# A change to a kernel

A Trainium2 kernel in raw Bass. Each change is traced through the code before it is run; then its result is given, and at the end why.

## The inputs

From the reference program:

~~~python
kernel_name = 'mk_perceiver_d2_seqx_r2_dd84e4'
~~~

The reference program's inputs, by name, type and shape:

~~~text
x: float32 [1, 512, 512]
ctx_1024: float32 [1, 8192, 512]
pos_BxS2: int32 [1, 8192]
mask_Bx1xSxS2_ik1: int32 [1, 1, 512, 8192]
L0_xattn_Wv: float32 [32, 32]
L0_xattn_Wk: float32 [32, 32]
L0_xattn_Wq: float32 [32, 32]
L0_xattn_Wo: float32 [512, 512]
L0_xattn_bo: float32 [512]
L0_attn_in_proj_w: float32 [512, 2048]
L0_attn_conv_w: float32 [1024, 4]
L0_attn_conv_b: float32 [1024]
L0_attn_x_proj_w: float32 [1024, 64]
L0_attn_dt_proj_w: float32 [32, 1024]
L0_attn_dt_proj_b: float32 [1024]
L0_attn_A_log: float32 [1024, 16]
L0_attn_D: float32 [1024]
L0_attn_out_proj_w: float32 [1024, 512]
L0_attn_ln_g: float32 [512]
L0_attn_ln_b: float32 [512]
L0_ffn_gate_w: float32 [8, 512]
L0_ffn_gate_bias: float32 [8]
L0_ffn_Wu: float32 [8, 2048, 512]
L0_ffn_bu: float32 [8, 2048]
L0_ffn_Wd: float32 [8, 512, 2048]
L0_ffn_bd: float32 [8, 512]
L0_ffn_sWu: float32 [2048, 512]
L0_ffn_sbu: float32 [2048]
L0_ffn_sWd: float32 [512, 2048]
L0_ffn_sbd: float32 [512]
L1_xattn_Wq: float32 [512, 512]
L1_xattn_Wk: float32 [512, 512]
L1_xattn_Wv: float32 [512, 512]
L1_xattn_Wo: float32 [512, 512]
L1_xattn_bo: float32 [512]
L1_attn_slope_rate: float32 [8, 1, 1]
L1_attn_qkvu_w: float32 [2048, 512]
L1_attn_qkvu_b: float32 [2048]
L1_attn_out_w: float32 [512, 512]
L1_attn_out_b: float32 [512]
L1_attn_theta: float32 [8, 1, 64]
L1_ffn_w_qkv: float32 [512, 1536]
L1_ffn_w_o: float32 [512, 512]
L1_ffn_g1: float32 [512]
L1_ffn_b1: float32 [512]
L1_ffn_wg: float32 [512, 8]
L1_ffn_w1: float32 [8, 512, 2048]
L1_ffn_bb1: float32 [8, 2048]
L1_ffn_w2: float32 [8, 2048, 512]
L1_ffn_bb2: float32 [8, 512]
L1_ffn_g2: float32 [512]
L1_ffn_b2: float32 [512]
~~~

## The kernel

This version passes the check below. Parts that the changes do not touch are left out, as marked.

~~~python
from contextlib import ExitStack
import concourse.bass as bass
from concourse import mybir
F32 = mybir.dt.float32
F32R = mybir.dt.float32r
BF16 = mybir.dt.bfloat16
F8 = mybir.dt.float8e4
I32 = mybir.dt.int32
ALU = mybir.AluOpType
ACT = mybir.ActivationFunctionType
AXIS_X = mybir.AxisListType.X
P = 128
T = 512
D = 512
S2 = 8192
TT = T // P
DT = D // P
H = 16
DH = D // H
E = 8
FF = 2048
BIG = 2.0 ** 67
NEG_BIG = -BIG
# ... lines 24 to 28 left out
QROWS = 3 * DH
NCH = H * NKC
DIN = 1024
NST = 16
DTR = 32
GT = DIN // P
NH = 4
# ... lines 36 to 38 left out
NU = FF // (FU * P)
# ... lines 40 to 44 left out
        self.ctx = ctx
# ... lines 46 to 51 left out
        self.xnT = self.sbuf(ctx, "xnT", [P, DT, T], F32)
        self.psum = ctx.enter_context(nc.psum_tensor("psum", [P, 8, 512], F32))
    def bank(self, n):
        return self.psum[:, n, :]
    def sbuf(self, ctx, name, shape, dt):
        self.ntmp += 1
        return ctx.enter_context(self.nc.sbuf_tensor(f"{name}_{self.ntmp}", shape, dt))
    def sem(self, name, keep=False):
        self.ntmp += 1
        s = self.nc.alloc_semaphore(name=f"{name}_{self.ntmp}")
        if not keep:
            self.live.append(s)
        return s
    def clear_old(self, e):
        for s in self.old:
            e.sem_clear(s)
        self.cleared, self.old = self.old, []
    def block_over(self):
        for s in self.cleared:
            self.nc.release_semaphore(s)
        self.cleared, self.old, self.live = [], self.live, []
    def dram(self, name, shape):
        return self.nc.dram_tensor(name, shape, F32, kind="Internal").ap()
def matmuls(e, out, terms, start=True, stop=True):
    ins = None
    for n, (lhsT, rhs) in enumerate(terms):
        ins = e.matmul(out, lhsT, rhs, start=start and n == 0, stop=stop and n == len(terms) - 1)
    return ins
# ... lines 80 to 85 left out
        def _(e):
            e.dma_start(k.x[:], k.i["x"].rearrange("o (i p) d -> p (o i) d", p=P)).then_inc(s_x, 16)
            e.wait_ge(s_x, 16)
            k.clear_old(e)
        @block.gpsimd
        def _(e):
            e.memset(k.ident[:], 0.0).then_inc(s_zero, 1)
            e.memset(k.ident_big[:], 0.0).then_inc(s_zero, 1)
            e.memset(k.ones[:], 1.0)
            e.wait_ge(s_zero, 2)
            e.affine_select(out=k.ident[:], in_=k.ident[:], compare_op=ALU.not_equal, fill=1.0, base=0,
                            pattern=[[-1, P]], channel_multiplier=1)
            e.affine_select(out=k.ident_big[:], in_=k.ident_big[:], compare_op=ALU.not_equal, fill=BIG, base=0,
                            pattern=[[-1, P]], channel_multiplier=1)
# ... lines 100 to 113 left out
        self.s_xT = k.sem("s_ln_xT")
    def dve_variance(self, v, src):
        for i in range(TT):
            v.bn_stats(self.stats[:, i, :], src[:, i, :]).then_inc(self.s_stats, 1)
        for i in range(TT):
            v.wait_ge(self.s_stats, i + 1)
            v.bn_aggr(self.mv[:, i, :], self.stats[:, i, :]).then_inc(self.s_stats, 1)
        v.wait_ge(self.s_stats, 2 * TT)
        v.tensor_scalar(self.rstd[:], self.mv[:, :, 1], 1e-5, None, ALU.add).then_inc(self.s_var, 1)
    def act_root(self, a):
        a.wait_ge(self.s_var, 1)
        a.activation(self.rstd[:], self.rstd[:], ACT.Sqrt).then_inc(self.s_root, 1)
    def dve_rows(self, v, dst, src):
        v.wait_ge(self.s_root, 1)
        v.reciprocal(self.rstd[:], self.rstd[:]).then_inc(self.s_rec, 1)
        v.wait_ge(self.s_rec, 1)
        for i in range(TT):
            v.tensor_scalar(dst[:, i, :], src[:, i, :], self.mv[:, i, 0:1], self.rstd[:, i:i + 1], ALU.subtract,
                            ALU.mult).then_inc(self.s_rows, 1)
# ... lines 133 to 143 left out
    def pe_turn(self, p, src):
        p.wait_ge(self.s_rows, TT)
        for c in range(DT):
            if c >= 2:
                p.wait_ge(self.s_xT, c - 1)
            for i in range(TT):
                ins = p.transpose(self.k.bank(c % 2)[:, i * P:(i + 1) * P], src[:, i, c * P:(c + 1) * P],
                                  self.k.ident[:])
            ins.then_inc(self.s_turned, 1)
    def dve_turned(self, v, dst, gain=None):
        for c in range(DT):
            v.wait_ge(self.s_turned, c + 1)
            if gain is None:
                v.tensor_copy(dst[:, c, :], self.k.bank(c % 2)).then_inc(self.s_xT, 1)
            else:
                v.tensor_scalar(dst[:, c, :], self.k.bank(c % 2), gain[:, 0, c:c + 1], gain[:, 1, c:c + 1],
                                ALU.mult, ALU.add).then_inc(self.s_xT, 1)
# ... lines 161 to 165 left out
    k.k0 = [k.dram(f"k0_{n}", [D, S2]) for n in ("hi", "lo")]
    k.k1 = [k.dram(f"k1_{n}", [D, S2]) for n in ("hi", "lo")]
    k.v1 = k.dram("v1_heads", [H, P, KT * DH])
# ... lines 169 to 176 left out
        norm = Norm(k, ctx)
# ... lines 178 to 187 left out
        s_vmm, s_vcp = k.sem("s_v_mm"), k.sem("s_v_copied")
# ... lines 189 to 192 left out
        k0 = [t.rearrange("(k p) n -> p k n", p=P) for t in k.k0]
        k1 = [t.rearrange("(k p) n -> p k n", p=P) for t in k.k1]
        v1 = k.v1.rearrange("h p n -> p h n")
# ... lines 196 to 277 left out
            def _(e):
                e.memset(m4, 0.0).then_inc(s_clear, 1)
                kept.pool(e, norm)
# ... lines 281 to 302 left out
                def split(s):
                    b = s % 2
                    e.wait_ge(s_raw[b], 16 * (s // 2 + 1))
                    if s >= 2:
                        e.wait_ge(s_vmm, VT * (s - 1))
                        e.wait_ge(s_k0[b], 32 * (s // 2))
                    e.tensor_copy(cx[b][0][:], raw[b][:]).then_inc(s_cxhi, 1)
                    e.wait_ge(s_cxhi, s + 1)
                    e.tensor_tensor(cx[b][1][:], raw[b][:], cx[b][0][:].bitcast(F32), ALU.subtract).then_inc(s_cxlo, 1)
# ... lines 312 to 339 left out
PAIRS = KT // 2
# ... lines 341 to 357 left out
        self.bank, self.user_before = {}, {}
# ... lines 359 to 375 left out
        self.bank[user], self.user_before[user] = n, self.user[n]
# ... lines 377 to 400 left out
        self.k, self.bias, self.rows = k, bias, rows
# ... lines 402 to 420 left out
        at = self.parts.start
        self.part = [prob[:, at + 2 * n:at + 2 * n + 2, :, :].rearrange("p n a t -> p (n a) t").bitcast(F32R) for n in range(2)]
        self.s_mm, self.s_hi, self.s_lo = k.sem("s_q_mm"), k.sem("s_q_hi"), k.sem("s_q_lo")
# ... lines 424 to 433 left out
        rows = slice(h * DH, (h + 1) * DH)
        for g, part in enumerate((0, 1, 0)):
# ... lines 436 to 470 left out
        self.xn = prob[:, 8:10, :, :].rearrange("p n a t -> p (n a) t")
        self.norm = Norm(k, ctx)
# ... lines 473 to 484 left out
        ins = e.matmul(self.k.bank(self.banks[c]), self.wq[:, d, c * P:(c + 1) * P], self.k.xnT[:, d, :], start=d == 0,
                       stop=d == DT - 1)
# ... lines 487 to 531 left out
    q_stack = [k.sbuf(ctx, "q_stack", [QROWS + 2, T], F32R) for _ in range(n_q)]
# ... lines 533 to 550 left out
    s_top, s_topT, s_mhi, s_mlo = k.sem("s_top"), k.sem("s_top_turned"), k.sem("s_m_hi"), k.sem("s_m_lo")
    s_score, s_exp, s_wave = k.sem("s_score"), k.sem("s_exp"), k.sem("s_wave")
# ... lines 553 to 556 left out
    s_osb, s_head, s_att, s_rec = k.sem("s_o_sb"), k.sem("s_head_out"), k.sem("s_att"), k.sem("s_den_rec")
# ... lines 558 to 571 left out
        kind, n = banks.user_before[kind, n]
# ... lines 573 to 1022 left out
        xn = k.sbuf(ctx, "xn", [P, TT, D], F32)
# ... lines 1024 to 1028 left out
        first, second = Norm(k, ctx), Norm(k, ctx)
        s_w = [k.sem("s_in_proj") for _ in range(DT)]
# ... lines 1031 to 1039 left out
            def _(e):
                for c in range(DT):
                    e.dma_start(w[:, c, :], k.i["L0_attn_in_proj_w"][c * P:(c + 1) * P, :]).then_inc(s_w[c], 16)
                e.dma_start(col[:, 0, :], k.i["L0_attn_ln_gC"]).then_inc(s_c, 16)
                e.dma_start(col[:, 1, :], k.i["L0_attn_ln_bC"]).then_inc(s_c, 16)
                e.dma_start(cw[:], k.i["L0_attn_conv_w"].rearrange("(k p) n -> p k n", p=P)).then_inc(s_c, 16)
                e.dma_start(cb[:], k.i["L0_attn_conv_bC"]).then_inc(s_c, 16)
                for dst, src in ((w_steps.xp, k.i["L0_attn_x_proj_w"].rearrange("(k p) n -> p k n", p=P)),
                                 (w_steps.dtw, k.i["L0_attn_dt_proj_w"]), (w_steps.dtb, k.i["L0_attn_dt_proj_bC"]),
                                 (w_steps.dcol, k.i["L0_attn_DC"]),
                                 (w_steps.a, k.i["L0_attn_A_log"].rearrange("(k p) n -> p k n", p=P))):
                    e.dma_start(dst[:], src).then_inc(s_steps, 16)
                k.clear_old(e)
                e.wait_ge(s_steps, 80)
            @block.gpsimd
            def _(e):
                for c in range(DT - 1):
                    e.wait_ge(s_whi, c + 1)
                    e.tensor_tensor(w_part[1][:, c, :], w[:, c, :], w_part[0][:, c, :].bitcast(F32), ALU.subtract
                                    ).then_inc(s_wlo, 1)
                for b in range(3):
                    e.memset(up[b][:, 0:PAD], 0.0).then_inc(s_pad, 1)
# ... lines 1062 to 1149 left out
    rows = DTR + 2 * NST
# ... lines 1151 to 1187 left out
            def _(e):
                e.wait_ge(s_dbc, 1)
                e.dma_start(bc_rows.rearrange("(n t) -> n t", t=T), dbc[DTR:, :]).then_inc(s_rows, 16)
                e.wait_ge(s_rows, 16)
                for g in range(per):
                    for n, done in enumerate((s_b, s_c)):
                        at = (n * NST + g * NH) * T
                        e.dma_start(spread[n][:, g * NH:(g + 1) * NH, :].rearrange("p n t -> p (n t)"),
                                    bc_rows[at:at + NH * T].partition_broadcast(P)).then_inc(done[g], 16)
                e.dma_start(k.xnT[:], out_w[:, 0:DT, :]).then_inc(s_half, 16)
                k.clear_old(e)
# ... lines 1199 to 1312 left out
def l0_scan(k):
# ... lines 1314 to 1316 left out
    with ExitStack() as outer:
# ... lines 1318 to 1323 left out
        with ExitStack() as ctx:
            w = k.sbuf(ctx, "out_proj", [P, GT - DT, D], F32)
            s_w, s_mm, s_x = k.sem("s_out_w"), k.sem("s_out_mm"), k.sem("s_x_added")
            with nc.Block() as block:
                @block.sync
                def _(e):
                    e.dma_start(w[:], out_w[:, DT:, :]).then_inc(s_w, 16)
                    k.clear_old(e)
                @block.tensor
                def _(e):
                    e.wait_ge(s_half, 16)
                    e.wait_ge(s_w, 16)
                    for i in range(TT):
                        rows = slice(i * P, (i + 1) * P)
                        matmuls(e, k.bank(i), [(zs[:, c, rows], k.xnT[:, c, :]) for c in range(DT)] +
                                [(zs[:, c, rows], w[:, c - DT, :]) for c in range(DT, GT)]).then_inc(s_mm, 1)
                @block.vector
                def _(e):
                    for i in range(TT):
                        e.wait_ge(s_mm, i + 1)
                        e.tensor_tensor(k.x[:, i, :], k.x[:, i, :], k.bank(i), ALU.add).then_inc(s_x, 1)
# ... lines 1345 to 1347 left out
GRP = 4
# ... lines 1349 to 1361 left out
ORDER = chunk_order()
# ... lines 1363 to 1369 left out
class Router:
# ... lines 1371 to 1373 left out
        self.before = k.sbuf(tmp, "before", [P, E, E], F32)
# ... lines 1375 to 1386 left out
        self.first = k.sbuf(tmp, "spill_first", [P, E], F32)
        self.spread = k.sbuf(tmp, "spread", [P, E, E], F32)
        self.at = k.sbuf(tmp, "slot_of_expert", [P, TT, E], F32)
# ... lines 1390 to 1401 left out
    def pool(self, g):
# ... lines 1403 to 1409 left out
        g.affine_select(out=self.before[:], in_=self.before[:], compare_op=ALU.is_gt, fill=0.0, base=0,
                        pattern=[[1, E], [-1, E]], channel_multiplier=0).then_inc(self.s_const, 1)
        g.affine_select(out=self.tri[:], in_=self.tri[:], compare_op=ALU.is_gt, fill=0.0, base=0,
                        pattern=[[1, P]], channel_multiplier=-1).then_inc(self.s_const, 1)
# ... lines 1414 to 1457 left out
        rows = [P, TT, E]
# ... lines 1459 to 1498 left out
        sel, st, n, rows = self.sel, self.s_step, self.steps, [P, TT, E]
# ... lines 1500 to 1553 left out
        self.k, self.cols, self.down_b = k, cols, down_b
        self.up = k.dram(f"up_bias_{k.ntmp}", [2, E, FF])
        self.down = k.dram(f"down_bias_{k.ntmp}", [2, E, D])
        self.part = [k.sbuf(tmp, f"up_bias_{n}", [P, P], F32R) for n in ("hi", "lo")]
        self.down_part = [k.sbuf(tmp, f"down_bias_{n}", [E, D], F32R) for n in ("hi", "lo")]
        self.s_mm, self.s_hi, self.s_lo = k.sem("s_bias_mm"), k.sem("s_bias_hi"), k.sem("s_bias_lo")
# ... lines 1560 to 1582 left out
        self.src, self.part = src, part
        self.s_hi, self.s_lo = k.sem("s_rows_hi"), k.sem("s_rows_lo")
# ... lines 1585 to 1593 left out
    def __init__(self, k, ctx, loaded, split, raw=()):
        self.loaded, self.split = loaded, split
        self.raw = [*raw] + [k.sbuf(ctx, "weight_raw", [P, FU, D], F32) for _ in range(RAW - len(raw))]
        self.hi = [k.sbuf(ctx, "weight_hi", [P, FU, D], F32R) for _ in range(RING)]
        self.lo = [k.sbuf(ctx, "weight_lo", [P, FU, D], F32R) for _ in range(RING)]
# ... lines 1599 to 1634 left out
class SlotRows:
    def __init__(self, k, ctx, rows, route, early, first, spare):
        self.k, self.rows, self.route, self.early, self.spare = k, rows, route, early, spare
# ... lines 1638 to 1644 left out
    def bank(self, g, n):
        if g > 0:
            return self.k.bank(6 + n % 2)
        return self.k.bank((6, 7, 4, 5, 6, 7, 4, 5)[n] if self.early else (6 + n) % 8)
# ... lines 1649 to 1655 left out
    def dve_pick(self, e, g, i):
        at = TT * g + i
# ... lines 1658 to 1666 left out
    def pe(self, e, g, n):
        c, part = divmod(n, 2)
        at = 2 * DT * g + n
# ... lines 1670 to 1683 left out
def sparse_experts(k, ctx, slots, route, bias, biases, weights, up_w, down_w, func, acc, spare):
# ... lines 1685 to 1692 left out
    hi, lo, s_wlo = weights.hi, weights.lo, weights.s_wlo
# ... lines 1694 to 1700 left out
    s_gelu, s_turn, s_hhi, s_hlo = k.sem("s_hidden"), k.sem("s_turned"), k.sem("s_h_hi"), k.sem("s_h_lo")
# ... lines 1702 to 1709 left out
    with nc.Block() as block:
        @block.sync
        def _(e):
# ... lines 1713 to 1728 left out
            for q, (kind, s) in enumerate(ORDER):
                b, u = divmod(s, NU)
                src = (up_w, down_w)[kind]
# ... lines 1732 to 1740 left out
        def _(e):
            for b in range(NBLK - 1):
                e.wait_ge(s_y, b + 1)
                e.dma_start(y_all[b * P:(b + 1) * P, :], y_sb[b % 2]).then_inc(s_stored[b % 2], 16)
            for n in range(2):
                e.wait_ge(s_stored[n], 16 * ((NBLK - n) // 2))
            e.wait_ge(s_kept, 6)
            for i in range(TT):
                for m in range(2):
                    e.indirect_dma_start(back(2 * i + m), None, y_all,
                                         bass.IndirectOffsetOnAxis(ap=kept_i[m][:, i:i + 1], axis=0)
                                         ).then_inc(s_back[2 * i + m], 16)
        @block.tensor
        def _(e):
# ... lines 1755 to 1798 left out
            for s in range(UNITS + 2):
# ... lines 1800 to 1805 left out
                g, at = divmod(s, GRP * NU)
# ... lines 1807 to 1818 left out
        def _(e):
# ... lines 1820 to 1843 left out
            for s in range(UNITS + 2):
# ... lines 1845 to 1853 left out
                g, at = divmod(s, GRP * NU)
# ... lines 1855 to 1860 left out
        def _(e):
# ... lines 1862 to 1891 left out
            for s in range(UNITS + 1):
# ... lines 1893 to 1897 left out
                g, at = divmod(s, GRP * NU)
# ... lines 1899 to 1916 left out
class SharedExpert:
    def __init__(self, k, ctx, up_w, down_w, up_b, down_b, acc, func, scale, tiles, x_part):
        self.k, self.up_w, self.down_w, self.up_b, self.down_b = k, up_w, down_w, up_b, down_b
        self.acc, self.func, self.scale = acc, func, scale
# ... lines 1921 to 1923 left out
        self.part = [[[tiles.hi[2 * b + n], tiles.lo[2 * b + n]] for n in range(2)] for b in range(2)]
# ... lines 1925 to 1991 left out
    def pe_down(self, e, s):
# ... lines 1993 to 1997 left out
        for i in range(TT):
            cols = slice(i * P, (i + 1) * P)
# ... lines 2000 to 2027 left out
def l0_experts(k):
    with ExitStack() as outer:
        xn = k.sbuf(outer, "xn", [P, TT, D], F32)
# ... lines 2031 to 2034 left out
        rows = Rows(k, xn, x_part)
        first = [k.sbuf(outer, f"x_then_slot_x_{n}", [P, DT, T], F32R)[:] for n in ("hi", "lo")]
        slots = SlotRows(k, outer, rows, to, True, first, xn)
        with ExitStack() as ctx:
            cols = k.sbuf(ctx, "up_b", [P, P], F32)
# ... lines 2040 to 2046 left out
            bias = BiasRows(k, ctx, cols, down_b[:])
            ex = SharedExpert(k, ctx, k.i["L0_ffn_sWu"], k.i["L0_ffn_sWd"], up_b, shared_b[:], k.x, ACT.Gelu, 0.1,
                              weights, first)
            s_w = k.sem("s_moe0")
            with k.nc.Block() as block:
                @block.sync
                def _(e):
# ... lines 2054 to 2062 left out
                    for q in range(weights.loaded):
                        kind, s = ORDER[q]
# ... lines 2065 to 2068 left out
                def _(e):
                    route.pool(e)
                    biases.pool(e)
                    e.wait_ge(s_w, 96)
                    ex.pool(e, norm.s_rows)
                    e.wait_ge(rows.s_lo, TT)
                    slots.pool(e)
# ... lines 2076 to 2149 left out
def l1_linear(k):
    nc, i = k.nc, k.i
    with ExitStack() as ctx:
# ... lines 2153 to 2168 left out
        block = k.sbuf(ctx, "head_blocks", [P, P], F32)
# ... lines 2170 to 2172 left out
        part = k.sbuf(ctx, "kv_sums", [P, 3, 2, P], F32)
        state = [k.sbuf(ctx, "state", [P, 2, TT, P], F32) for _ in range(2)]
        rs = k.sbuf(ctx, "rs", [P, TT], F32)
        xn = k.sbuf(ctx, "xn_then_gated", [P, TT, D], F32)
        gated, sq = xn, turns
        later = ["u0", "q2", "k2", "q3", "k3", "u1", "u2", "u3"]
        norm = Norm(k, ctx)
        s_c, s_pairs = k.sem("s_linc"), k.sem("s_pairs")
        s_w = {n: k.sem("s_linw_" + n) for n in w}
        s_tril, s_idx, s_block, s_xb = k.sem("s_tril"), k.sem("s_idx"), k.sem("s_head_blocks"), k.sem("s_x_plus_b")
        s_latemm, s_late, s_vmm, s_v = k.sem("s_late_mm"), k.sem("s_late"), k.sem("s_v_mm"), k.sem("s_v")
        s_base, s_ang, s_tab, s_decay = k.sem("s_base_angle"), k.sem("s_angle"), k.sem("s_tab"), k.sem("s_decay")
        s_qkmm, s_silu, s_qk = k.sem("s_qk_mm"), k.sem("s_qk_silu"), k.sem("s_qk")
# ... lines 2186 to 2199 left out
        with nc.Block() as blk:
# ... lines 2201 to 2217 left out
            def _(e):
# ... lines 2219 to 2222 left out
                e.affine_select(out=tril[:], in_=tril[:], compare_op=ALU.is_ge, fill=0.0, base=0, pattern=[[1, P]],
                                channel_multiplier=-1).then_inc(s_tril, 1)
# ... lines 2225 to 2236 left out
            def _(e):
# ... lines 2238 to 2281 left out
                def project_later(name):
                    at = later.index(name)
                    if at > 0:
                        e.wait_ge(s_late, at)
                    kind, m = name[0], int(name[1])
# ... lines 2287 to 2291 left out
                for c in range(2):
                    for n, name in enumerate("qk"):
                        e.wait_ge(s_w[name], 16 * DT)
                        if c > 0:
                            e.wait_ge(s_silu, n + 1)
                        matmuls(e, k.bank(n), [(w[name][:, d, chunk(c)], k.xnT[:, d, :]) for d in range(DT)]
                                ).then_inc(s_qkmm, 1)
                e.wait_ge(s_w["v"], 16)
                for m in range(TT):
                    matmuls(e, k.bank(2 + m), [(k.xnT[:, d, chunk(m)], w["v"][:, d, :]) for d in range(DT)]
                            ).then_inc(s_vmm, 1)
# ... lines 2303 to 2329 left out
                e.wait_ge(s_w["o"], 16)
# ... lines 2331 to 2341 left out
            def _(e):
                norm.act_root(e)
                e.wait_ge(s_c, n_c)
                for ab in range(2):
                    e.activation(pairs3[head(ab), :, :], heads3[head(ab), :, ab::2], ACT.Copy).then_inc(s_pairs, 1)
                for ab in range(2):
                    e.activation(slope_c[head(ab), :], slope[head(ab), ab::2], ACT.Exp).then_inc(s_decay, 1)
                e.wait_ge(s_tril, 2)
                for h in range(LH):
                    e.activation(decay[:, h, :], tril[:], ACT.Exp, scale=slope[:, h:h + 1]).then_inc(s_decay, 1)
                e.wait_ge(s_pairs, 2)
                for c in range(2):
                    for n, dst in enumerate((q, kk)):
                        e.wait_ge(s_qkmm, 2 * c + n + 1)
                        e.activation(dst[:, 0, c, :], k.bank(n), ACT.Silu, bias=bqk[:, n, c:c + 1]).then_inc(s_silu, 1)
# ... lines 2357 to 2359 left out
                def take_later(name):
                    kind, m = name[0], int(name[1])
                    e.wait_ge(s_latemm, later.index(name) + 1)
                    if kind == "u":
                        e.activation(uT[:, m, :], k.bank(7), ACT.Identity, bias=bu[:, m:m + 1]).then_inc(s_late, 1)
                    else:
                        n = "qk".index(kind)
                        e.activation((q, kk)[n][:, 0, m, :], k.bank(7), ACT.Silu, bias=bqk[:, n, m:m + 1]).then_inc(s_late, 1)
                def key_rows(c):
                    for n in range(2):
# ... lines 2370 to 2372 left out
                        e.activation(kt[c % 2][:, n, :, :], by_chunk(k.bank(n)), ACT.Copy).then_inc(s_kt, 1)
# ... lines 2374 to 2395 left out
            def _(e):
                def tables():
                    base = tab[:, 1, :, :]
# ... lines 2399 to 2401 left out
                    for n, shift in enumerate((PI / 2, 0.0)):
                        ang = tab[:, n, :, :]
                        at = 8 * n
                        if n > 0:
                            e.wait_ge(s_ang, at)
                        e.tensor_scalar(turns[:], base, 1 / (2 * PI), shift / (2 * PI), ALU.mult, ALU.add
                                        ).then_inc(s_ang, 1)
                        e.wait_ge(s_ang, at + 1)
                        e.tensor_scalar(turns[:], turns[:], MAGIC, None, ALU.add).then_inc(s_ang, 1)
                        e.wait_ge(s_ang, at + 2)
                        e.tensor_scalar(turns[:], turns[:], MAGIC, None, ALU.subtract).then_inc(s_ang, 1)
                        for m, c in enumerate((C1, C2, C3)):
                            e.wait_ge(s_ang, at + 3 + m)
                            e.scalar_tensor_tensor(out=ang, in0=turns[:], scalar=-c, in1=base if m == 0 else ang,
                                                   op0=ALU.mult, op1=ALU.add).then_inc(s_ang, 1)
                        e.wait_ge(s_ang, at + 6)
                        e.tensor_scalar(ang, ang, shift, PI, ALU.add, ALU.min).then_inc(s_ang, 1)
                        e.wait_ge(s_ang, at + 7)
                        e.tensor_scalar(ang, ang, -PI, None, ALU.max).then_inc(s_ang, 1)
                def turned(c):
                    for m, (kind, buf) in enumerate((("k", kk), ("q", q))):
                        if c < 2:
                            e.wait_ge(s_silu, 2 * c + 2 - m)
                        else:
                            e.wait_ge(s_late, later.index(f"{kind}{c}") + 1)
# ... lines 2427 to 2437 left out
                def states(c):
# ... lines 2439 to 2445 left out
                    first, last, three = (part[:, n, :, :] for n in range(3))
# ... lines 2447 to 2451 left out
                    e.tensor_tensor(first, kv0, kv1, ALU.add).then_inc(s_state, 1)
                    e.tensor_tensor(last, kv2, kv3, ALU.add).then_inc(s_state, 1)
                    e.wait_ge(s_state, 7 * c + 2)
                    e.tensor_tensor(three, first, kv2, ALU.add).then_inc(s_state, 1)
# ... lines 2456 to 2458 left out
                    e.scalar_tensor_tensor(out=to[2], in0=first, scalar=ex, in1=kv3, op0=ALU.mult, op1=ALU.add
# ... lines 2460 to 2462 left out
                norm.dve_variance(e, k.x)
                norm.dve_rows(e, xn, k.x)
                norm.dve_turned(e, k.xnT)
# ... lines 2466 to 2470 left out
                for m in range(TT):
                    e.wait_ge(s_vmm, m + 1)
# ... lines 2473 to 2477 left out
                for c in range(DT):
# ... lines 2479 to 2484 left out
                    e.wait_ge(s_late, later.index(f"u{c}") + 1)
                    e.tensor_tensor(gated[:, c, :], k.bank(6), uT[:, c, :], ALU.mult).then_inc(s_o, 1)
                e.wait_ge(s_ss, 1)
                e.tensor_scalar(rs[:], k.bank(2)[:, 0:TT], 1.0 / D, 1e-6, ALU.mult, ALU.add).then_inc(s_rs, 1)
                e.wait_ge(s_root, 1)
                e.reciprocal(rs[:], rs[:]).then_inc(s_rs, 1)
                e.wait_ge(s_rs, 2)
                for m in range(TT):
                    e.wait_ge(s_proj, m + 1)
                    e.wait_ge(s_xb, TT)
                    e.scalar_tensor_tensor(out=k.x[:, m, :], in0=k.bank((0, 1, 4, 5)[m]), scalar=rs[:, m:m + 1],
                                           in1=k.x[:, m, :], op0=ALU.mult, op1=ALU.add).then_inc(s_x, 1)
# ... lines 2497 to 2635 stand in the diff
                    e.tensor_tensor_reduce(out=s_sb[n % NS][:, 0:width], in0=k.bank(n % 3)[:, 0:width],
                                           in1=causal[:, off:off + width], scale=1.0, scalar=-3.0e38, op0=ALU.add,
                                           op1=ALU.max, accum_out=t1).then_inc(s_top, 1)
# ... lines 2639 to 2677 stand in the diff
    with ExitStack() as outer:
        vectors = k.sbuf(outer, "g1_b1_b2_down_b", [P, FU, D], F32)
        gains, down_b = [vectors[:, n, :] for n in range(3)], vectors[0:E, 3, :]
        wo = k.sbuf(outer, "w_o", [P, DT, D], F32)
        xn = k.sbuf(outer, "xn", [P, TT, D], F32)
        gw = k.sbuf(outer, "gate_w", [P, DT, E], F32)
        cols = k.sbuf(outer, "up_b", [P, P], F32)
        s_wo, s_small = k.sem("s_ffn_wo", keep=True), k.sem("s_ffn_small", keep=True)
        loads = [(wo[:], i["L1_ffn_w_o"].rearrange("(k p) n -> p k n", p=P), s_wo),
                 (gw[:], i["L1_ffn_wg"].rearrange("(k p) n -> p k n", p=P), s_small),
                 (cols[:], i["L1_ffn_bb1C"], s_small), (down_b, i["L1_ffn_bb2"], s_small)]
# ... lines 2689 to 2699 stand in the diff
        with ExitStack() as ctx:
            norm = Norm(k, ctx)
            route = Router(k, ctx, to, gw, None, True)
            bias = BiasRows(k, ctx, cols, down_b)
            s_proj, s_o, s_xb = k.sem("s_o_mm"), k.sem("s_o_added"), k.sem("s_x_plus_b2")
            with nc.Block() as block:
                @block.sync
                def _(e):
                    bias.sp(e)
                    biases.sp_first(e, bias)
                    k.clear_old(e)
                @block.gpsimd
                def _(e):
                    biases.pool(e)
                    route.pool(e)
                    e.wait_ge(norm.s_rows, TT)
                    slots.pool(e)
                @block.tensor
                def _(e):
                    e.wait_ge(s_wo, 16)
                    for m in range(TT):
                        matmuls(e, k.bank(2 + m), [(k.xnT[:, c, m * P:(m + 1) * P], wo[:, c, :]) for c in range(DT)]
                                ).then_inc(s_proj, 1)
                    e.wait_ge(s_small, 7 * 16)
                    bias.pe(e)
                    norm.pe_turn(e, hh)
                    e.wait_ge(norm.s_xT, DT)
                    route.pe_logits(e)
                    route.pe_count(e)
                @block.scalar
                def _(e):
                    e.wait_ge(s_small, 7 * 16)
                    bias.act(e)
                    norm.act_root(e)
                    e.wait_ge(norm.s_rows, TT)
                    rows.act(e)
                    route.act(e)
                @block.vector
                def _(e):
                    for m in range(TT):
                        e.wait_ge(s_proj, m + 1)
                        e.tensor_tensor(xn[:, m, :], xn[:, m, :], k.bank(2 + m), ALU.add).then_inc(s_o, 1)
                    e.wait_ge(s_o, TT)
                    e.wait_ge(s_small, 7 * 16)
                    norm.dve_variance(e, xn)
                    norm.dve_rows_gained(e, hh, xn, gains[0], lambda m: gains[1])
                    norm.dve_turned(e, k.xnT)
                    bias.dve(e)
# ... lines 2748 to 2752 left out
            k.block_over()
        with ExitStack() as ctx:
            weights = ExpertWeights(k, ctx, 0, 0, (wo, vectors))
            sparse_experts(k, ctx, slots, to, bias, biases, weights, i["L1_ffn_w1"], i["L1_ffn_w2"], ACT.Gelu_apprx_tanh, hh,
                           k.xnT)
def l1_ffn(k):
    nc, i = k.nc, k.i
    with ExitStack() as outer:
        hh = k.sbuf(outer, "h", [P, TT, D], F32)
        gain2 = k.sbuf(outer, "g2", [P, D], F32)
        x_part = [k.sbuf(outer, f"h_rows_{n}", [P, TT, D], F32R) for n in ("hi", "lo")]
        to = Routes(k, outer)
        causal_and_experts(k, hh, gain2, x_part, to)
        last = Norm(k, outer)
        s_out = [k.sem("s_out") for _ in range(TT)]
        with nc.Block() as block:
            @block.vector
            def _(e):
                last.dve_variance(e, hh)
                last.dve_rows_gained(e, k.x, hh, gain2[:], lambda m: k.x[:, m, :])
            @block.scalar
            def _(e):
                last.act_root(e)
            @block.sync
            def _(e):
                rows = k.out.rearrange("o (i p) d -> p (o i) d", p=P)
                for m in range(TT):
                    e.wait_ge(last.s_rows, m + 1)
                    e.dma_start(rows[:, m, :], k.x[:, m, :]).then_inc(s_out[m], 16)
                for m in range(TT):
                    e.wait_ge(s_out[m], 16)
                k.clear_old(e)
# ... lines 2785 to 2804 left out
    ctx = a["ctx_1024"][0]
# ... lines 2806 to 2838 left out
def kernel(**inputs):
# ... lines 2840 to 2844 left out
    for name, value in _laid_out(inputs).items():
        value = np.ascontiguousarray(value)
        arrays["in_" + name] = value
        aps[name] = nc.dram_tensor("in_" + name, value.shape, mybir.dt.from_np(value.dtype),
                                   kind="ExternalInput").ap()
# ... lines 2850 to 2853 left out
~~~

## The check

Each version is built for the chip and then run in the instruction-level simulator with its race detector on. The run must end, and the outputs must be finite and agree with the reference within bounds. A version can fail by a data race, a semaphore race, a deadlock, NaN or inf, wrong values, a read of memory that it has not written, or a refusal by the build. The simulator fills memory that was never written with NaN and refuses most reads of bytes that still belong to an earlier tile.

## Change 1, to the kernel above

~~~diff
--- before.py
+++ after.py
@@ -2497,139 +2497,202 @@
         k.block_over()
 NG = 4
 NS, NB = 5, NG + 3
-def causal_projections(k, ctx, xn, v, stack, causal, loads):
+VALUE_BANK, PIECE_BANK = 6, 7
+CHUNKS = ["q0", "k0", "v0", "q1", "k1", "v1", "v2", "v3", "q2", "k2", "q3", "k3"]
+FRONT = 6
+PIECES_FROM = {"v2": 0, "v3": 4, "q2": 8, "k2": 12, "q3": 20, "k3": 24}
+def causal_attention(k, ctx, xn, loads):
     nc, i = k.nc, k.i
-    with ExitStack() as tmp:
-        w = k.sbuf(tmp, "w_qkv", [P, DT, 3 * D], F32)
-        qT = k.sbuf(tmp, "qT", [P, DT, T], F32)
-        kT = k.sbuf(tmp, "kT", [P, DT, T], F32)
-        part = [k.sbuf(tmp, n, [P, DT, T], F32R) for n in ("part_hi", "part_lo")]
-        norm = Norm(k, tmp)
-        s_w, s_causal, s_stack = k.sem("s_ffnw"), k.sem("s_causal"), k.sem("s_stack")
-        s_qkmm, s_qkcp, s_vmm, s_vcp = k.sem("s_qk_mm"), k.sem("s_qk_copied"), k.sem("s_v_mm"), k.sem("s_v_copied")
-        s_hi, s_lo = k.sem("s_part_hi"), k.sem("s_part_lo")
-        with nc.Block() as block:
-            @block.sync
-            def _(e):
-                e.dma_start(w[:], i["L1_ffn_w_qkv"].rearrange("(k p) n -> p k n", p=P)).then_inc(s_w, 16)
-                for dst, src, sem in loads:
-                    e.dma_start(dst, src).then_inc(sem, 16)
-                for n in range(2):
-                    e.wait_ge(s_lo, n + 1)
-                    for r, lo in enumerate(((0, 1, 0), (0, 0, 1))[n]):
-                        for g in range(4):
-                            e.dma_start(stack[n][r * DH:(r + 1) * DH, g, :, :].bitcast(F32),
-                                        part[lo][g * DH:(g + 1) * DH, :, :].bitcast(F32)).then_inc(s_stack, 16)
-                    e.wait_ge(s_stack, 12 * 16 * (n + 1))
-                k.clear_old(e)
-            @block.gpsimd
-            def _(e):
-                e.memset(causal[:], 0.0).then_inc(s_causal, 1)
-                e.wait_ge(s_causal, 1)
-                e.affine_select(out=causal[:], in_=causal[:], compare_op=ALU.is_ge, fill=NEG_BIG, base=(TT - 1) * P,
-                                pattern=[[-1, (TT - 1) * P + T]], channel_multiplier=1)
-            @block.tensor
-            def _(e):
-                norm.pe_turn(e, xn)
-                e.wait_ge(norm.s_xT, DT)
-                e.wait_ge(s_w, 16)
-                for n in range(2 * DT):
-                    if n >= 2:
-                        e.wait_ge(s_qkcp, n - 1)
-                    cols = slice(n * P, (n + 1) * P)
-                    matmuls(e, k.bank(2 + n % 2), [(w[:, c, cols], k.xnT[:, c, :]) for c in range(DT)]
-                            ).then_inc(s_qkmm, 1)
-                for m in range(TT):
-                    if m < 2:
-                        e.wait_ge(s_qkcp, 2 * DT - 1 + m)
-                    else:
-                        e.wait_ge(s_vcp, m - 1)
-                    matmuls(e, k.bank(2 + m % 2), [(k.xnT[:, c, m * P:(m + 1) * P], w[:, c, 2 * D:]) for c in range(DT)]
-                            ).then_inc(s_vmm, 1)
-            @block.scalar
-            def _(e):
-                norm.act_root(e)
-                for n in range(2 * DT):
-                    e.wait_ge(s_qkmm, n + 1)
-                    e.activation((qT, kT)[n // DT][:, n % DT, :], k.bank(2 + n % 2), ACT.Copy).then_inc(s_qkcp, 1)
-                for m in range(TT):
-                    e.wait_ge(s_vmm, m + 1)
-                    e.activation(v[:, m, :], k.bank(2 + m % 2), ACT.Copy).then_inc(s_vcp, 1)
-            @block.vector
-            def _(e):
-                norm.dve_variance(e, k.x)
-                norm.dve_rows(e, xn, k.x)
-                norm.dve_turned(e, k.xnT)
-                for n, dst in enumerate((qT, kT)):
-                    e.wait_ge(s_qkcp, DT * (n + 1))
-                    if n > 0:
-                        e.wait_ge(s_stack, 12 * 16)
-                    e.tensor_copy(part[0][:], dst[:]).then_inc(s_hi, 1)
-                    e.wait_ge(s_hi, n + 1)
-                    e.tensor_tensor(part[1][:], dst[:], part[0][:].bitcast(F32), ALU.subtract).then_inc(s_lo, 1)
-        k.block_over()
-def causal_heads(k, ctx, v, stack, causal):
-    nc = k.nc
+    w = k.sbuf(ctx, "w_qkv", [P, DT, 3 * D], F32)
+    v = k.sbuf(ctx, "v", [P, TT, D], F32)
+    part = {(kind, b): [k.sbuf(ctx, f"{kind}_{n}", [P, T], F32R) for n in ("hi", "lo")] for kind in "qk" for b in range(2)}
+    stack = {kind: k.sbuf(ctx, f"{kind}_stack", [QROWS, 2, NG, T], F32R) for kind in "qk"}
+    causal = k.sbuf(ctx, "causal", [P, (TT - 1) * P + T], F32)
     s_sb = [k.sbuf(ctx, "s", [P, T], F32) for _ in range(NS)]
     pT = [k.sbuf(ctx, "probT", [P, TT, P], F32) for _ in range(NB)]
+    att0 = k.sbuf(ctx, "att_first", [P, T], F32)
     top = k.sbuf(ctx, "top", [P, TT, H], F32)
     den = k.sbuf(ctx, "den", [P, TT, H], F32)
+    norm = Norm(k, ctx)
+    s_w, s_causal = k.sem("s_ffnw"), k.sem("s_causal")
+    s_cmm, s_chi, s_clo, s_free = k.sem("s_chunk_mm"), k.sem("s_chunk_hi"), k.sem("s_chunk_lo"), k.sem("s_v_copied")
+    s_stack, s_klow = [[k.sem(f"s_{n}") for _ in range(2)] for n in ("stack", "k_stack_low")]
     s_score, s_top, s_exp, s_div = k.sem("s_score"), k.sem("s_top"), k.sem("s_exp"), k.sem("s_divided")
     s_turn, s_tdve, s_tact = k.sem("s_turned"), k.sem("s_probT_dve"), k.sem("s_probT_act")
-    s_val, s_att = k.sem("s_values"), k.sem("s_att")
+    s_val, s_att, s_moved = k.sem("s_values"), k.sem("s_att"), k.sem("s_att_moved")
     scale = DH ** -0.5
-    todo = [(i, h) for i in range(TT) for h in range(H)]
-    N = len(todo)
+    units = [(c, m, g) for c in range(DT) for m in range(TT) for g in range(NG)]
+    N = len(units)
+    of_qk, of_v = [c for c in CHUNKS if c[0] != "v"], [c for c in CHUNKS if c[0] == "v"]
+    def chunk_bank(name):
+        at = CHUNKS.index(name)
+        return (PIECE_BANK, VALUE_BANK)[at % 2] if at < FRONT else PIECE_BANK
+    def chunk_taken(name):
+        return (s_free, of_v.index(name) + 1) if name[0] == "v" else (s_clo, of_qk.index(name) + 1)
+    def bank_before(name):
+        return next((c for c in reversed(CHUNKS[:CHUNKS.index(name)]) if chunk_bank(c) == chunk_bank(name)), None)
+    def wait_for_stack(e, c):
+        e.wait_ge(s_stack[c % 2], 5 * NG * 16 * (c // 2 + 1))
+        e.wait_ge(s_klow[c % 2], NG * 16 * (c // 2 + 1))
+    def finished(n, after):
+        return [name for name, first in PIECES_FROM.items() if first + DT - 1 + after == n]
     def copied(n):
         return (s_tdve, n // 4 + 1) if n % 4 == 0 else (s_tact, n - n // 4)
+    def stack_rows(e, kind, c, rows, done):
+        e.wait_ge(s_clo, of_qk.index(f"{kind}{c}") + 1)
+        if c >= 2:
+            e.wait_ge(s_score, NG * TT * (c - 1))
+        for r in rows:
+            lo = {"q": (0, 1, 0), "k": (0, 0, 1)}[kind][r]
+            for g in range(NG):
+                e.dma_start(stack[kind][r * DH:(r + 1) * DH, c % 2, g, :].bitcast(F32),
+                            part[kind, c % 2][lo][g * DH:(g + 1) * DH, :].bitcast(F32)).then_inc(done[c % 2], 16)
     with nc.Block() as block:
         @block.sync
         def _(e):
+            e.dma_start(w[:], i["L1_ffn_w_qkv"].rearrange("(k p) n -> p k n", p=P)).then_inc(s_w, 16)
+            for dst, src, sem in loads:
+                e.dma_start(dst, src).then_inc(sem, 16)
             k.clear_old(e)
+            for c in range(DT):
+                stack_rows(e, "q", c, (0, 1, 2), s_stack)
+                stack_rows(e, "k", c, (0, 1), s_stack)
+            for b in range(2):
+                e.wait_ge(s_stack[b], 5 * NG * 16 * 2)
+        @block.gpsimd
+        def _(e):
+            e.memset(causal[:], 0.0).then_inc(s_causal, 1)
+            e.wait_ge(s_causal, 1)
+            e.affine_select(out=causal[:], in_=causal[:], compare_op=ALU.is_ge, fill=NEG_BIG, base=(TT - 1) * P,
+                            pattern=[[-1, (TT - 1) * P + T]], channel_multiplier=1).then_inc(s_causal, 1)
+            for c in range(DT):
+                stack_rows(e, "k", c, (2,), s_klow)
+            e.wait_ge(s_cmm, len(CHUNKS))
+            e.wait_ge(s_att, 1)
+            e.tensor_copy(k.xnT[:, 0, :], att0[:]).then_inc(s_moved, 1)
         @block.tensor
         def _(e):
+            def piece(name, d):
+                kind, m = name[0], int(name[1])
+                if d == 0 and bank_before(name) is not None:
+                    e.wait_ge(*chunk_taken(bank_before(name)))
+                rows = slice(m * P, (m + 1) * P)
+                if kind == "v":
+                    lhsT, rhs = k.xnT[:, d, rows], w[:, d, 2 * D:]
+                else:
+                    first = "qk".index(kind) * D + m * P
+                    lhsT, rhs = w[:, d, first:first + P], k.xnT[:, d, :]
+                ins = e.matmul(k.bank(chunk_bank(name)), lhsT, rhs, start=d == 0, stop=d == DT - 1)
+                if d == DT - 1:
+                    ins.then_inc(s_cmm, 1)
             def scores(n):
-                i, h = todo[n]
-                width = (i + 1) * P
+                c, m, g = units[n]
+                width = (m + 1) * P
+                if m == 0 and g == 0:
+                    wait_for_stack(e, c)
                 if n >= 3:
                     e.wait_ge(s_top, 2 * (n - 3) + 1)
-                e.matmul(k.bank(n % 3)[:, 0:width], stack[0][:, h % 4, h // 4, i * P:(i + 1) * P],
-                         stack[1][:, h % 4, h // 4, 0:width], start=True, stop=True).then_inc(s_score, 1)
+                e.matmul(k.bank(n % 3)[:, 0:width], stack["q"][:, c % 2, g, m * P:(m + 1) * P],
+                         stack["k"][:, c % 2, g, 0:width], start=True, stop=True).then_inc(s_score, 1)
             def turn(n):
-                i, h = todo[n]
+                m = units[n][1]
                 e.wait_ge(s_div, 2 * n + 2)
                 if n >= 3:
                     e.wait_ge(*copied(n - 3))
-                for m in range(i + 1):
-                    ins = e.transpose(k.bank(3 + n % 3)[:, m * P:(m + 1) * P], s_sb[n % NS][:, m * P:(m + 1) * P],
+                for a in range(m + 1):
+                    ins = e.transpose(k.bank(3 + n % 3)[:, a * P:(a + 1) * P], s_sb[n % NS][:, a * P:(a + 1) * P],
                                       k.ident[:])
                 ins.then_inc(s_turn, 1)
             def values(n):
-                i, h = todo[n]
-                out = k.bank(6 + i % 2)[:, (h // NG) * P:(h // NG + 1) * P]
+                c, m, _ = units[n]
+                out = k.bank(VALUE_BANK)[:, m * P:(m + 1) * P]
                 for g in range(NG):
                     e.wait_ge(*copied(n + g))
-                if i >= 2 and h == 0:
-                    e.wait_ge(s_att, i - 1)
-                for m in range(i + 1):
+                e.wait_ge(s_free, m + 1)
+                if m == 0 and c == 0:
+                    e.wait_ge(*chunk_taken(CHUNKS[FRONT - 1]))
+                if m == 0 and c > 0:
+                    e.wait_ge(s_att, c)
+                for a in range(m + 1):
                     for g in range(NG):
-                        ins = e.matmul(out[g * DH:(g + 1) * DH, :], v[:, m, (h + g) * DH:(h + g + 1) * DH],
-                                       pT[(n + g) % NB][:, m, :], start=m == 0, stop=m == i, skip_group_check=True)
+                        h = NG * c + g
+                        ins = e.matmul(out[g * DH:(g + 1) * DH, :], v[:, a, h * DH:(h + 1) * DH],
+                                       pT[(n + g) % NB][:, a, :], start=a == 0, stop=a == m, skip_group_check=True)
                 ins.then_inc(s_val, 1)
+            norm.pe_turn(e, xn)
+            e.wait_ge(norm.s_xT, DT)
+            e.wait_ge(s_w, 16)
+            for name in CHUNKS[:FRONT]:
+                for d in range(DT):
+                    piece(name, d)
             for n in range(N + 5):
                 if n < N:
                     scores(n)
                 if 3 <= n <= N + 2:
                     turn(n - 3)
+                for name, first in PIECES_FROM.items():
+                    if first <= n < first + DT:
+                        piece(name, n - first)
                 if n >= 5 and (n - 5) % NG == NG - 1:
                     values(n - 5 - (NG - 1))
+        @block.scalar
+        def _(e):
+            def take(name):
+                kind, m = name[0], int(name[1])
+                e.wait_ge(s_cmm, CHUNKS.index(name) + 1)
+                if kind == "v":
+                    e.activation(v[:, m, :], k.bank(chunk_bank(name)), ACT.Copy).then_inc(s_free, 1)
+                    return
+                if m >= 2:
+                    wait_for_stack(e, m - 2)
+                e.activation(part[kind, m % 2][0][:], k.bank(chunk_bank(name)), ACT.Copy).then_inc(s_chi, 1)
+            norm.act_root(e)
+            for name in CHUNKS[:FRONT]:
+                take(name)
+            for n in range(N + 5):
+                if n < N:
+                    c, m, g = units[n]
+                    h = NG * c + g
+                    s, t1 = s_sb[n % NS][:, 0:(m + 1) * P], top[:, m, h:h + 1]
+                    e.wait_ge(s_top, 2 * n + 2)
+                    e.activation(s, s, ACT.Exp, scale=scale, bias=t1, accum_out=den[:, m, h:h + 1]).then_inc(s_exp, 1)
+                for name in finished(n, 1):
+                    take(name)
+                if 3 <= n <= N + 2 and (n - 3) % 4 != 0:
+                    t = n - 3
+                    m = units[t][1]
+                    e.wait_ge(s_turn, t + 1)
+                    if t >= NB:
+                        e.wait_ge(s_val, (t - NB) // NG + 1)
+                    e.activation(pT[t % NB][:, 0:m + 1, :], k.bank(3 + t % 3)[:, 0:(m + 1) * P].rearrange(
+                        "p (k q) -> p k q", q=P), ACT.Copy).then_inc(s_tact, 1)
+                if n >= 5 and (n - 5) % (NG * TT) == NG * TT - 1:
+                    c = (n - 5) // (NG * TT)
+                    e.wait_ge(s_val, TT * (c + 1))
+                    if c == 1:
+                        e.wait_ge(s_cmm, len(CHUNKS))
+                    e.activation(k.xnT[:, c, :] if c else att0[:], k.bank(VALUE_BANK), ACT.Copy).then_inc(s_att, 1)
         @block.vector
         def _(e):
+            def split(name):
+                kind, m = name[0], int(name[1])
+                if kind == "v":
+                    return
+                hi, lo = part[kind, m % 2]
+                e.wait_ge(s_chi, of_qk.index(name) + 1)
+                e.tensor_tensor(lo[:], k.bank(chunk_bank(name)), hi[:].bitcast(F32), ALU.subtract).then_inc(s_clo, 1)
+            norm.dve_variance(e, k.x)
+            norm.dve_rows(e, xn, k.x)
+            norm.dve_turned(e, k.xnT)
+            for name in CHUNKS[:FRONT]:
+                split(name)
+            e.wait_ge(s_causal, 2)
             for n in range(N + 5):
                 if n < N:
-                    i, h = todo[n]
-                    width, off = (i + 1) * P, (TT - 1 - i) * P
-                    t1 = top[:, i, h:h + 1]
+                    c, m, g = units[n]
+                    h = NG * c + g
+                    width, off = (m + 1) * P, (TT - 1 - m) * P
+                    t1 = top[:, m, h:h + 1]
                     e.wait_ge(s_score, n + 1)
                     if n >= NS:
                         e.wait_ge(s_turn, n - NS + 1)
@@ -2639,39 +2702,23 @@
                     e.wait_ge(s_top, 2 * n + 1)
                     e.tensor_scalar(t1, t1, -scale, None, ALU.mult).then_inc(s_top, 1)
                 if 1 <= n <= N:
-                    i, h = todo[n - 1]
-                    s, d1 = s_sb[(n - 1) % NS][:, 0:(i + 1) * P], den[:, i, h:h + 1]
+                    c, m, g = units[n - 1]
+                    h = NG * c + g
+                    s, d1 = s_sb[(n - 1) % NS][:, 0:(m + 1) * P], den[:, m, h:h + 1]
                     e.wait_ge(s_exp, n)
                     e.reciprocal(d1, d1).then_inc(s_div, 1)
                     e.wait_ge(s_div, 2 * n - 1)
                     e.tensor_scalar(s, s, d1, None, ALU.mult).then_inc(s_div, 1)
+                for name in finished(n, 2):
+                    split(name)
                 if 3 <= n <= N + 2 and (n - 3) % 4 == 0:
-                    m, (i, h) = n - 3, todo[n - 3]
-                    e.wait_ge(s_turn, m + 1)
-                    if m >= NB:
-                        e.wait_ge(s_val, (m - NB) // NG + 1)
-                    e.tensor_copy(pT[m % NB][:, 0:i + 1, :], k.bank(3 + m % 3)[:, 0:(i + 1) * P].rearrange(
+                    t = n - 3
+                    m = units[t][1]
+                    e.wait_ge(s_turn, t + 1)
+                    if t >= NB:
+                        e.wait_ge(s_val, (t - NB) // NG + 1)
+                    e.tensor_copy(pT[t % NB][:, 0:m + 1, :], k.bank(3 + t % 3)[:, 0:(m + 1) * P].rearrange(
                         "p (k q) -> p k q", q=P)).then_inc(s_tdve, 1)
-        @block.scalar
-        def _(e):
-            for n in range(N + 5):
-                if n < N:
-                    i, h = todo[n]
-                    s, t1 = s_sb[n % NS][:, 0:(i + 1) * P], top[:, i, h:h + 1]
-                    e.wait_ge(s_top, 2 * n + 2)
-                    e.activation(s, s, ACT.Exp, scale=scale, bias=t1, accum_out=den[:, i, h:h + 1]).then_inc(s_exp, 1)
-                if 3 <= n <= N + 2 and (n - 3) % 4 != 0:
-                    m, (i, h) = n - 3, todo[n - 3]
-                    e.wait_ge(s_turn, m + 1)
-                    if m >= NB:
-                        e.wait_ge(s_val, (m - NB) // NG + 1)
-                    e.activation(pT[m % NB][:, 0:i + 1, :], k.bank(3 + m % 3)[:, 0:(i + 1) * P].rearrange(
-                        "p (k q) -> p k q", q=P), ACT.Copy).then_inc(s_tact, 1)
-                if n >= 5 and (n - 5) % H == H - 1:
-                    i = (n - 5) // H
-                    e.wait_ge(s_val, (H // NG) * (i + 1))
-                    e.activation(k.xnT[:, :, i * P:(i + 1) * P], k.bank(6 + i % 2).rearrange("p (c q) -> p c q", q=P),
-                                 ACT.Copy).then_inc(s_att, 1)
     k.block_over()
 def causal_and_experts(k, hh, gain2, x_part, to):
     nc, i = k.nc, k.i
@@ -2689,11 +2736,7 @@
         loads += [(g, i["L1_ffn_" + key].partition_broadcast(P), s_small)
                   for g, key in zip((*gains, gain2[:]), ("g1", "b1", "b2", "g2"))]
         with ExitStack() as ctx:
-            v = k.sbuf(ctx, "v", [P, TT, D], F32)
-            stack = [k.sbuf(ctx, n, [QROWS, 4, DT, T], F32R) for n in ("q_stack", "k_stack")]
-            causal = k.sbuf(ctx, "causal", [P, (TT - 1) * P + T], F32)
-            causal_projections(k, ctx, xn, v, stack, causal, loads)
-            causal_heads(k, ctx, v, stack, causal)
+            causal_attention(k, ctx, xn, loads)
         biases = ExpertBiases(k, outer)
         rows = Rows(k, hh, x_part)
         slots = SlotRows(k, outer, rows, to, False, [k.sbuf(outer, f"slot_x_{n}", [P, DT, D], F32R)[:] for n in ("hi", "lo")], xn)
~~~

### Trace

1. The diff, hunk by hunk.
 - `causal_projections` and `causal_heads` merge into `causal_attention`, one block. New constants: `VALUE_BANK` 6, `PIECE_BANK` 7, `CHUNKS`, `FRONT` 6, `PIECES_FROM`.
 - Buffers: `w`, `v`, `part[kind, b]`, two `stack` tensors [96, 2, 4, 512], `causal`, five `s_sb`, seven `pT`, `att0`, `top`, `den`.
 - Semaphores: `s_cmm`, `s_chi`, `s_clo`, `s_free`, `s_stack[2]`, `s_klow[2]`, `s_moved`.
 - Sync/gpsimd: stack DMAs per chunk. Gpsimd also copies `att0` to `k.xnT[:, 0, :]`.
 - Tensor: `piece` steps interleaved with scores, turns and values; unit order is (c, m, g).
 - Scalar: `take`, exp, probT copies, attention output per c. Vector: `split`, maxima, division, one copy in four.
 - The caller drops its own `v`, `stack`, `causal`.

2. Space. Old peak of the replaced part: v 8 + stacks 64 + causal 3.5 + w 24 + qT/kT 16 + part 16 = 131.5 KiB plus Norm. New: 24 + 8 + 16 + 32 + 3.5 + 10 + 14 + 2 + 0.5 = 110 KiB plus Norm. It shrinks, so there is no space failure.

3. Stack semaphores. Per c, sync issues (3 + 2) × 4 = 20 DMAs, which add 320 to `s_stack[c % 2]`; gpsimd issues 4, which add 64 to `s_klow[c % 2]`. Can DMAs of c = 2 help meet the wait for c = 0? They are held by `e.wait_ge(s_score, NG * TT * (c - 1))` = 16, and the c = 0 scores come after `wait_for_stack(e, 0)`, which waits for 320 and 64. All 20 + 4 DMAs of c = 0 have landed by then. The same wait keeps the stack slot from being overwritten under the PE. Closed.

4. `part` reuse. `take("q2")` runs `wait_for_stack(e, 0)` before it writes `part["q", 0][0]`. `split` writes lo only after `s_chi`, so that write is ordered as well. Closed. The operand `lo = bank - hi` has one PSUM input, which the Trainium skill's PSUM page allows.

5. Front chunks and banks. q0:7, k0:6, v0:7, q1:6, k1:7, v1:6. Waits at d == 0: v0 on `s_clo` 1, q1 on `s_clo` 2, k1 on `s_free` 1, v1 on `s_clo` 3. `s_clo` follows `s_chi`, so both readers have finished with the bank. ACT takes them in CHUNKS order and DVE splits in the same order, and neither needs a later PE instruction. The front runs through.

6. Values. Bank 6, columns m*P. c = 0, m = 0 waits `chunk_taken("v1")` = `s_free` 2; c > 0 waits `s_att` c. Groups of different m are one after another, and the g rows lie in separate quadrants, so a `start` clears no open group. `v[:, a, :]` for a ≤ m is covered by `e.wait_ge(s_free, m + 1)`. Closed.

7. Overwrite of `xnT` while chunks read it. c = 0 goes to `att0`; c = 1 waits `s_cmm` 12; gpsimd waits `s_cmm` 12 and `s_att` 1. Chunk c holds features c*128 onwards at partition g*32, the layout that the output projection reads. Closed as a race.

8. Progress of the loops. Does each wait in `piece` get met by something that needs no later PE work? In one PE trip n the order is `scores(n)`, `turn(n - 3)`, `piece`, `values`.
 - n = 0: v2 d = 0; `bank_before` is k1, so `s_clo` 4, from the front. Met.
 - n = 4: v3 d = 0 waits `s_free` 3, from `take("v2")` at ACT trip `finished(n, 1)`: 0 + 3 + 1 = 4. ACT trip 4 first waits `s_top` 10, from DVE trip 4, which needs `s_score` 5, that is `scores(4)`, issued earlier in this PE trip. Met.
 - n = 8: q2 d = 0 waits `s_free` 4, from `take("v3")` at ACT trip 8. It needs `s_top` 18, from DVE trip 8: `s_score` 9 (already issued) and `s_turn` 4 (`turn(3)`, PE trip 6). Met. `values(0)` follows in the same trip; `copied(0..3)` comes from DVE trip 3 and ACT trips 4 to 6. Met.

9. n = 12: k2 d = 0. `bank_before("k2")` is "q2", since both sit in `PIECE_BANK`. `chunk_taken("q2")` is `(s_clo, of_qk.index("q2") + 1)` = (`s_clo`, 5). The fifth `s_clo` increment is `split("q2")` on the vector engine, in trip `finished(n, 2)`: first + DT - 1 + after = 8 + 3 + 2 = 13. Where in trip 13? After the first part, which holds `e.wait_ge(s_score, n + 1)` = 14 under `if n < N`, and 13 < 64. The 14th `s_score` increment is `scores(13)`, the first instruction of PE trip 13, behind the k2 wait of PE trip 12 in the PE's program.

10. Could anything break that ring? PE has issued `scores(0..12)`, so `s_score` reaches 13 at most. DVE finishes trip 12 and stops at `s_score` ≥ 14. `take("q2")` on ACT is at trip 12 (8 + 3 + 1) and needs `s_top` 26 from DVE trip 12, so `s_chi` 5 does arrive, but only `split` raises `s_clo`, and it is called nowhere else after the front. The PE's queue may pull weight loads ahead, but the Trainium skill states that matmuls stay in program order, and a wait blocks them. So PE waits on `s_clo` 5, DVE waits on `s_score` 14, each for ever.

11. Same shape later: k3 starts at 24 and waits `s_clo` 7, from `split("q3")` at DVE trip 20 + 3 + 2 = 25, which needs `scores(25)`. It would stop too. By contrast q3 at 20 waits `s_clo` 6, from `split("k2")` at DVE trip 17, which would be met. v2/v3 pass because ACT frees their bank one trip earlier.

12. Weighing. No race was found in the printed accesses before trip 12, and the stack, `part` and bank reuse checks close. The ring in steps 9 and 10 depends on no timing: it is met on every schedule, as program order on PE and DVE plus two waits. The forecast is a hang in the causal attention block, with the tensor engine at the first piece of k2 and the vector engine at the score of unit 13.

Verdict before the run: it deadlocks (chance of passing: 2 in 100).

### Result

The version deadlocked.

~~~text
DeadlockException: Deadlock detected!
simulate(): machine quiescent with 11 timeline(s) still parked — deadlock:
  Core 0: PE waits for DVE, DVE waits for PE.
  Core 0: PE is stuck at I-38137 (Matmult, kernel.py:2585): s_chunk_lo_641 (Sem192) is 4 and must be >= 5. DVE I-39220 (TensorTensor, kernel.py:2683) would add 1, but comes 6 instructions after I-39211, where DVE is stuck; 3 more instructions would add to it.
  Core 0: DVE is stuck at I-39211 (EventSemaphore, just before kernel.py:2699): s_score_647 (Sem198) is 13 and must be >= 14. PE I-38152 (Matmult, kernel.py:2595) would add 1, but comes 11 instructions after I-38137, where PE is stuck; 50 more instructions would add to it.
  Core 0: SP is stuck at I-37919 (EventSemaphore, just before kernel.py:2548): s_chunk_lo_641 (Sem192) is 4 and must be >= 5. DVE I-39220 (TensorTensor, kernel.py:2683) would add 1, but comes 6 instructions after I-39211, where DVE is stuck; 3 more instructions would add to it.
  Core 0: ACT is stuck at I-38810 (Activation, kernel.py:2658): s_top_648 (Sem199) is 26 and must be >= 28. DVE I-45309 (ISA, kernel.py:2699) would add 1, but comes 2 instructions after I-39211, where DVE is stuck; 101 more instructions would add to it.
  Core 0: PL is stuck at I-37986 (EventSemaphore, just before kernel.py:2548): s_chunk_lo_641 (Sem1
~~~

## Trying a fix

Steps 9 and 10 found this ring: PE at the first piece of `k2` needs `s_chunk_lo` 5, while DVE needs `s_score` 14. Step 11 found the same slip at `k3`. Each start in `PIECES_FROM` must follow its releasing trip's scores: 13 and 25.

~~~diff
--- before.py
+++ after.py
@@ -2501,5 +2501,5 @@
 CHUNKS = ["q0", "k0", "v0", "q1", "k1", "v1", "v2", "v3", "q2", "k2", "q3", "k3"]
 FRONT = 6
-PIECES_FROM = {"v2": 0, "v3": 4, "q2": 8, "k2": 12, "q3": 20, "k3": 24}
+PIECES_FROM = {"v2": 0, "v3": 4, "q2": 8, "k2": 13, "q3": 20, "k3": 25}
 def causal_attention(k, ctx, xn, loads):
     nc, i = k.nc, k.i
~~~

`scores(13)` and `scores(25)` now precede the waits that `split("q2")` and `split("q3")` release. `k2` is split in trip 18, before `q3` at 20; `k3` is split in trip 30, before its scores at 48. Its last piece, in trip 28, precedes the wait for `s_cmm` 12 in trip 36. No buffer grows. The remaining risk is a race or wrong values that the hang hid, chiefly in the later trips or the final copy into `k.xnT`. Chance of passing: 86 in 100.

The patched version passed the check.

The pass confirms that starting `k2` and `k3` one trip later removes the deadlock on the simulator; the patched version was not run on a chip. The patch cures the fault and keeps the interleaving, starting each of these two chunks one trip later. The `k3` start was not tested alone. Another place is the vector loop: by the code, splitting at `finished(n, 1)` would also precede the blocking score wait, but no run tried it.

## Why change 1 failed

A chunk of `PIECES_FROM` whose predecessor in the bank is a q or k chunk that is also in `PIECES_FROM` must start at least DT + 1 = 5 trips after that predecessor starts: the rule follows from `finished(n, 2)` and from the score that leads each vector trip. Before the change, `causal_projections` finished all chunks in a block of its own, so no chunk's bank wait stood ahead of a score.

A chip would hang too (not run): the Trainium skill's hang page names an unsatisfiable set of semaphore waits as a cause, and its PSUM page keeps matmuls in program order.

The trace in hindsight. The forecast was right: step 9 decided it, with step 10 closing the ring. The second ring, in step 11, was not reached by the failing run. The reason that step 11 gives for `v2` and `v3` fits the waits of `v3` and `q2`, which follow a v chunk in the bank; `v2` follows `k1`, which DVE splits in the front. The patched version, different only in `PIECES_FROM`, has neither, and its pass also settles for the simulator the race, reuse and space checks of steps 2 to 7.

To carry over. When projection pieces are interleaved by trip number into a pipelined loop, compute for each piece the trip in which the previous user of its PSUM bank is drained, and check that the waits ahead of that drain need no PE instruction placed after the piece.
